# A change to a kernel

A Trainium2 kernel in Tile. Each change is traced through the code before it is run; then its result is given, and at the end why.

## The inputs

From the reference program:

~~~python
kernel_name = 'mk_seq_postln_d1_jaxref_r4_233e1b'
_drawn_inputs = setup_inputs
def setup_inputs(seed: int=0):
    np.random.seed(seed)
    _w = jnp.asarray
    def _L0_attn_setup():
        import jax, jax.numpy as jnp
        import numpy as np
        D_MODEL = 512
        HEADS = 16
        HEAD_DIM = D_MODEL // HEADS
        key = jax.random.key(seed)
        k1, k2, k3 = jax.random.split(key, 3)
        B, S = (1, 512)
        x = jax.random.normal(k1, (B, S, D_MODEL), dtype=jnp.float32)
        Wqkv_w = jax.random.normal(k2, (D_MODEL + 2 * HEAD_DIM, D_MODEL), dtype=jnp.float32) * D_MODEL ** (-0.5)
        Wqkv_b = jnp.zeros((D_MODEL + 2 * HEAD_DIM,), dtype=jnp.float32)
        out_w = jax.random.normal(k3, (D_MODEL, D_MODEL), dtype=jnp.float32) * D_MODEL ** (-0.5)
        out_b = jnp.zeros((D_MODEL,), dtype=jnp.float32)
        return {'x': x, 'Wqkv_w': Wqkv_w, 'Wqkv_b': Wqkv_b, 'out_w': out_w, 'out_b': out_b}
    _L0_attn_in = _L0_attn_setup()
    def _L0_ffn_setup():
        import jax, jax.numpy as jnp
        import numpy as np
        B, S, D, E, FF, TOPK = (4, 512, 512, 8, 128, 2)
        key = jax.random.key(seed)
        k0, k1, k2, k3, k4 = jax.random.split(key, 5)
        x = jax.random.normal(k0, (B, S, D), dtype=jnp.float32)
        router_w = jax.random.normal(k1, (E, D), dtype=jnp.float32) * 0.02
        w1 = jax.random.normal(k2, (E, D, FF), dtype=jnp.float32) * 0.02
        w2 = jax.random.normal(k3, (E, FF, D), dtype=jnp.float32) * 0.02
        w3 = jax.random.normal(k4, (E, D, FF), dtype=jnp.float32) * 0.02
        return {'x': x, 'router_w': router_w, 'w1': w1, 'w2': w2, 'w3': w3}
    _L0_ffn_in = _L0_ffn_setup()
    _d = {'L0_attn_x': _L0_attn_in['x'], 'L0_attn_Wqkv_w': _L0_attn_in['Wqkv_w'], 'L0_attn_Wqkv_b': _L0_attn_in['Wqkv_b'], 'L0_attn_out_w': _L0_attn_in['out_w'], 'L0_attn_out_b': _L0_attn_in['out_b'], 'L0_ffn_router_w': _L0_ffn_in['router_w'], 'L0_ffn_w1': _L0_ffn_in['w1'], 'L0_ffn_w2': _L0_ffn_in['w2'], 'L0_ffn_w3': _L0_ffn_in['w3']}
    _x0 = _d['L0_attn_x']
    _d['L0_attn_x'] = jax.random.normal(jax.random.fold_in(jax.random.key(seed), 1), (2, 2048, 512), dtype=_x0.dtype)
    del _x0
    return _d
def setup_inputs(seed=0):
    import zlib
    import numpy as np
    out = dict(_drawn_inputs(seed))
    spreads = {'L0_attn_Wqkv_b': (0.0, 0.1), 'L0_attn_out_b': (0.0, 0.1)}
    factors = {'L0_ffn_router_w': 3.723, 'L0_ffn_w1': 3.29, 'L0_ffn_w2': 3.215, 'L0_ffn_w3': 3.214}
    for name, (base, spread) in spreads.items():
        noise = np.random.default_rng([zlib.crc32(name.encode()), seed]).standard_normal(out[name].shape)
        drawn = base * np.exp(spread * noise) if base else spread * noise
        out[name] = jnp.asarray(drawn.astype(out[name].dtype))
    for name, factor in factors.items():
        out[name] = (out[name] * factor).astype(out[name].dtype)
    return out
~~~

## The kernel

This version passes the check below. Parts that the changes do not touch are left out, as marked.

~~~python
import math
from collections import deque
from contextlib import ExitStack
import concourse.bass as bass
import concourse.tile as tile
from concourse import mybir
from concourse._compat import with_exitstack
from concourse.masks import make_identity
F32 = mybir.dt.float32
BF16 = mybir.dt.bfloat16
U32 = mybir.dt.uint32
I32 = mybir.dt.int32
AF = mybir.ActivationFunctionType
ALU = mybir.AluOpType
AX = mybir.AxisListType
PSUM = bass.MemoryType.PSUM
P = 128
HD = 32
NG = 4
TG = 4
# ... lines 21 to 26 stand in the diff
    ctx: ExitStack,
    tc: tile.TileContext,
    x: bass.AP,
    wqkv: bass.AP,
    bqkv: bass.AP,
    wout: bass.AP,
    bout: bass.AP,
    wrouter: bass.AP,
    w1: bass.AP,
    w2: bass.AP,
    w3: bass.AP,
    out: bass.AP,
):
    nc = tc.nc
    B, S, D = x.shape
    E, _, FF = w1.shape
    NHH = D // P
    NDC = D // P
    GPB = S // GT
    NGRP = B * GPB
    NT = NGRP * TG
    TPB = GPB * TG
    EB = 4
    scale = 1.0 / math.sqrt(HD)
    const = ctx.enter_context(tc.tile_pool(name="const", bufs=1))
    wts = ctx.enter_context(tc.tile_pool(name="wts", bufs=1))
    def quad(g):
        return slice(g * HD, (g + 1) * HD)
    def mm(*args, **kwargs):
        return tc.keep_in_program_order(nc.tensor.matmul(*args, **kwargs))
    def tr(*args):
        return tc.keep_in_program_order(nc.tensor.transpose(*args))
    ident = const.tile([P, P], F32, name="ident")
    make_identity(nc, ident)
    ident_b = const.tile([P, P], BF16, name="ident_b")
    nc.vector.tensor_copy(ident_b, ident)
# ... lines 63 to 81 stand in the diff
    iota_e = const.tile([P, TG, E], F32, name="iota_e")
    nc.gpsimd.iota(
        iota_e, pattern=[[0, TG], [1, E]], base=0, channel_multiplier=0,
        allow_small_or_imprecise_dtypes=True,
    )
    neg_half = const.tile([P, TG], F32, name="neg_half")
    nc.vector.memset(neg_half, -0.5)
    fine = const.tile([P, NT, D // HD], F32, name="fine")
    bq_sb = const.tile([P, NHH], F32, name="bq_sb")
    bkv_sb = const.tile([P, 1], F32, name="bkv_sb")
    bo_sb = const.tile([P, D], F32, name="bo_sb")
    wqT = wts.tile([P, NDC, D], F32, name="wqT")
    wkvT = wts.tile([P, NDC, NG, HD], F32, name="wkvT")
    woT = wts.tile([P, NHH, D], F32, name="woT")
    wrT = wts.tile([P, NDC, E], F32, name="wrT")
    w1_sb = wts.tile([P, NDC, E, FF], BF16, name="w1_sb")
    w3_sb = wts.tile([P, NDC, E, FF], BF16, name="w3_sb")
    w2_sb = wts.tile([P, E, D], BF16, name="w2_sb")
    def run(full):
# ... lines 101 to 163 stand in the diff
                for dc in range(NDC):
                    nc.gpsimd.dma_start(
                        w_sb[:, dc, :, :],
                        w[:, dc * P : (dc + 1) * P, :].rearrange("e p f -> p e f"),
                    )
            nc.gpsimd.dma_start(w2_sb, w2.rearrange("e p d -> p e d"))
        kT, v, qTs = {}, {}, {}
        def project(G, xt):
            st = {}
            def turn(t):
                if t == 0:
                    st["xT"] = grp.tile([P, NDC, GT], F32, tag="xT", name="xT", bufs=1)
                p_t = bank()
                for dc in range(NDC):
                    tr(p_t[:, dc * P : (dc + 1) * P], xt[:, t, dc * P : (dc + 1) * P], ident)
                nc.scalar.copy(
                    st["xT"][:, :, t * P : (t + 1) * P],
# ... lines 181 to 196 stand in the diff
                    kT_g[: last.start, :], p_kv[: last.start, :], AF.Identity,
                    bias=bkv_sb[: last.start, :],
                )
                nc.scalar.activation(
                    vT[last, :], p_kv[last, :], AF.Identity, bias=bkv_sb[last, :]
                )
                nc.vector.tensor_scalar(
                    kT_g[last, :], p_kv[:HD, :], bkv_sb[:HD, :], None, ALU.add
                )
                st["vT"] = vT
            def values():
                last = quad(NG - 1)
                p_v = bank()
                for t in range(TG):
                    tr(
                        p_v[:, t * HD : (t + 1) * HD], st["vT"][last, t * P : (t + 1) * P],
                        ident[last, last],
                    )
# ... lines 215 to 300 stand in the diff
            nc.vector.bn_aggr(mv, s)
        def normalize(o, y, mv):
            r = sml.tile([P, 2], F32, tag="r", name="r")
            nc.vector.tensor_scalar(r[:, 1:2], mv[:, 1:2], EPS, None, ALU.add)
            nc.gpsimd.tensor_tensor(r[:, 0:1], r[:, 1:2], neg_half[:, 0:1], ALU.pow)
            nc.vector.tensor_scalar(r[:, 1:2], mv[:, 0:1], r[:, 0:1], -1.0, ALU.mult, ALU.mult)
            nc.scalar.activation(o, y, AF.Identity, bias=r[:, 1:2], scale=r[:, 0:1])
        x1s = {}
        def after(T, acc, c_sb, xt):
            G, t = divmod(T, TG)
            st = {}
            def sums():
                p_l = bank(F32, (P, NHH, P))
                for g in range(NG):
                    mm(p_l[quad(g), :, :], ones, acc[:, g, :, :], start=True, stop=True)
                lT = att.tile([P, D // HD, HD], F32, tag="lT", name="lT", bufs=1)
                nc.vector.transpose(
                    lT.rearrange("p a b -> p (a b)"), p_l.rearrange("p h k -> p (h k)")
                )
                nc.vector.tensor_scalar(fine[:, T, :], lT[:, :, 0], LIMIT, None, ALU.is_le)
                rl = sml.tile([P, D // HD], F32, tag="rl", name="rl")
                nc.vector.reciprocal(rl, lT[:, :, 0])
                nc.vector.tensor_copy(lT, rl[:, :, None].to_broadcast([P, D // HD, HD]))
                rT = att.tile([P, D], F32, tag="rT", name="rT", bufs=1)
                nc.vector.transpose(rT, lT.rearrange("p a b -> p (a b)"))
# ... lines 326 to 338 stand in the diff
                nc.vector.tensor_add(y, p_o, xt[:, t, :])
# ... lines 340 to 352 stand in the diff
                p_t = bank()
                for dc in range(NDC):
                    tr(p_t[:, dc * P : (dc + 1) * P], x1[:, t, dc * P : (dc + 1) * P], ident)
                x1T = ffn.tile([P, NDC, P], F32, tag="x1T", name="x1T")
                nc.scalar.copy(x1T, p_t.rearrange("p (c k) -> p c k", c=NDC))
                nc.gpsimd.tensor_copy(st["x1b"][:, :, t * P : (t + 1) * P], x1T)
                st["x1T", t] = x1T
            def score(t):
                p_r = bank()
                for dc in range(NDC):
                    mm(
                        p_r[:, :E], st["x1T", t][:, dc, :], wrT[:, dc, :],
                        start=(dc == 0), stop=(dc == NDC - 1),
# ... lines 366 to 418 stand in the diff
                    tr(p_t[:, e, :], st["h", t][:, e, :], ident_b)
# ... lines 420 to 575 stand in the diff
        name="pck", bufs=1, space=PSUM
    ) as pck:
        worst = chk.tile([P, 1], F32, name="worst")
        nc.vector.tensor_reduce(worst, fine, AX.XY, ALU.min)
        p_w = pck.tile([1, P], F32, name="p_w")
        tr(p_w, worst, ident)
        low = chk.tile([1, 1], F32, name="low")
        nc.vector.tensor_reduce(low, p_w, AX.X, ALU.min)
        bad = chk.tile([1, 1], I32, name="bad")
        nc.vector.tensor_scalar(bad, low, -1.0, 1.0, ALU.mult, ALU.add)
        flag = nc.values_load(bad, min_val=0, max_val=1, skip_runtime_bounds_check_because="it is 1 less a flag that is 0 or 1")
    with tc.If(flag):
        run(True)
_INS = [
    'L0_attn_x', 'L0_attn_Wqkv_w', 'L0_attn_Wqkv_b', 'L0_attn_out_w', 'L0_attn_out_b',
    'L0_ffn_router_w', 'L0_ffn_w1', 'L0_ffn_w2', 'L0_ffn_w3',
]
def kernel(**inputs):
# ... lines 594 to 600 left out
    for name in _INS:
        a = _np.ascontiguousarray(inputs[name])
        arrays[f"in_{name}_dram"] = a
        args.append(
            nc.dram_tensor(
                f"in_{name}_dram", a.shape, _mybir.dt.from_np(a.dtype), kind="ExternalInput"
# ... lines 607 to 609 left out
    args.append(nc.dram_tensor("out_0_dram", shape, F32, kind="ExternalOutput").ap())
# ... lines 611 to 614 left out
~~~

## The check

Each version is built for the chip and then run in the instruction-level simulator with its race detector on. The run must end, and the outputs must be finite and agree with the reference within bounds. A version can fail by a data race, a semaphore race, a deadlock, NaN or inf, wrong values, a read of memory that it has not written, or a refusal by the build. The simulator fills memory that was never written with NaN and refuses most reads of bytes that still belong to an earlier tile. Tile gives a tile its slot at its first write; tiles of one tag take their slots in the order in which the code first writes them, while other ready work may be reordered; a deadlock over slots is found when the kernel is built. The race detector takes semaphore waits and drains, with what follows from them, as order. Queue order serves between TensorE's matmuls and transposes, except in the row-tile case below; on another engine it does not order a compute instruction's write after an earlier compute instruction's read, whatever the distance. It also counts as data races, when nothing orders them, two engines on one PSUM bank and 32-partition quadrant, reads included; two matmuls from different row tiles of one tiling mode into one bank and quadrant; and two Pool instructions in which different Q7 cores both read or both write the same 16 partitions, the cores being counted from each operand's start partition. A wait on an engine's compute instruction covers its earlier compute instructions. Most reads of SBUF or PSUM bytes last written under another tensor's name are refused, padding included.

## Change 1, to the kernel above

~~~diff
--- before.py
+++ after.py
@@ -21,6 +21,10 @@
 GT = TG * P
 MASKED = -1.0e30
 EPS = 1e-5
+NSH = 4
+LEAD = 4
+X1B = 3
+HB = 2
 LIMIT = 1.0e20
 @with_exitstack
 def mqa_postln_moe_postln(
@@ -63,19 +67,17 @@
     ones = const.tile([P, HD], F32, name="ones")
     nc.vector.memset(ones, 1.0)
     mask_qk = const.tile([P, NHH, P], BF16, name="mask_qk")
-    mask_kq = const.tile([P, NHH, P], BF16, name="mask_kq")
-    for m, step, ch in ((mask_qk, -1, 1), (mask_kq, 1, -1)):
-        nc.gpsimd.memset(m, 0.0)
-        nc.gpsimd.affine_select(
-            out=m, in_=m, compare_op=ALU.is_ge, fill=MASKED, base=0,
-            pattern=[[0, NHH], [step, P]], channel_multiplier=ch,
-        )
+    nc.gpsimd.memset(mask_qk, 0.0)
+    nc.gpsimd.affine_select(
+        out=mask_qk, in_=mask_qk, compare_op=ALU.is_ge, fill=MASKED, base=0,
+        pattern=[[0, NHH], [-1, P]], channel_multiplier=1,
+    )
     neg = const.tile([P, P], BF16, name="neg")
     nc.vector.memset(neg, 0.0)
     for g in range(NG):
         nc.vector.memset(neg[g * HD : g * HD + 2, :], -1.0)
     shifts = []
-    for i in range(2):
+    for i in range(NSH):
         sh = const.tile([P, NHH, NG, HD], BF16, name=f"shift{i}")
         nc.vector.memset(sh, 0.0)
         shifts.append(sh)
@@ -101,63 +103,87 @@
         es = ExitStack()
         kvp = es.enter_context(tc.tile_pool(name="kv", bufs=GPB + 1))
         grp = es.enter_context(tc.tile_pool(name="grp", bufs=2))
-        x1p = es.enter_context(tc.tile_pool(name="x1p", bufs=3))
+        x1p = es.enter_context(tc.tile_pool(name="x1p", bufs=X1B))
         att = es.enter_context(tc.tile_pool(name="att", bufs=2))
         ptp = es.enter_context(tc.tile_pool(name="pt", bufs=3))
         ffn = es.enter_context(tc.tile_pool(name="ffn", bufs=2))
         sml = es.enter_context(tc.tile_pool(name="sml", bufs=4))
-        psc = es.enter_context(tc.tile_pool(name="psc", bufs=2, space=PSUM))
+        psc = es.enter_context(tc.tile_pool(name="psc", bufs=1, space=PSUM))
         psa = es.enter_context(tc.tile_pool(name="psa", bufs=1, space=PSUM))
         psm = es.enter_context(tc.tile_pool(name="psm", bufs=3, space=PSUM))
-        def pair():
-            return psc.tile([P, 2, NHH, P], F32, tag="sc", name="sc")
+        def four_banks():
+            return psc.tile([P, NG, NHH, P], F32, tag="sc", name="sc")
         def bank(dtype=F32, shape=(P, 512)):
             return psm.tile(list(shape), dtype, tag="m", name="m")
+        threads = []
+        clock = [0.0]
+        count = [0]
+        def put(due, steps, wait=0.0):
+            threads.append([due, count[0], clock[0] + wait, deque(steps)])
+            count[0] += 1
+            threads.sort(key=lambda th: th[:2])
+        def take(th):
+            us, _, f = th[3].popleft()
+            clock[0] = max(clock[0], th[2])
+            f()
+            clock[0] += us
+            if th[3]:
+                th[2] = clock[0] + th[3][0][1]
+            else:
+                threads[:] = [o for o in threads if o is not th]
+            return us
+        def ready():
+            for th in threads:
+                if th[2] <= clock[0]:
+                    return th
+            return None
         def load_x(G):
             b, gi = divmod(G, GPB)
             xt = grp.tile([P, TG, D], F32, tag="x", name="xt")
-            nc.sync.dma_start(
-                xt, x[b, gi * GT : (gi + 1) * GT, :].rearrange("(t p) d -> p t d", p=P)
-            )
+            for t in range(TG):
+                s0 = gi * GT + t * P
+                nc.sync.dma_start(xt[:, t, :], x[b, s0 : s0 + P, :])
             return xt
-        def prep_weights():
-            wq_n = grp.tile([P, NHH, D], F32, tag="qT", name="wq_n")
-            wkv_n = ffn.tile([2 * HD, D], F32, tag="a", name="wkv_n")
-            wo_n = grp.tile([P, NHH, D], F32, tag="qT", name="wo_n")
-            wr_n = ffn.tile([E, D], F32, tag="a", name="wr_n")
-            nc.scalar.dma_start(wkv_n, wqkv[D:, :])
-            nc.scalar.dma_start(wq_n, wqkv[:D, :].rearrange("(h p) d -> p h d", p=P))
+        nat = {}
+        def load_weights():
+            nat["wkv"] = ffn.tile([2 * HD, D], F32, tag="a", name="wkv_n")
+            nat["wq"] = grp.tile([P, NHH, D], F32, tag="qT", name="wq_n")
+            nat["wo"] = grp.tile([P, NHH, D], F32, tag="qT", name="wo_n")
+            nat["wr"] = ffn.tile([E, D], F32, tag="a", name="wr_n")
+            nc.scalar.dma_start(nat["wkv"], wqkv[D:, :])
+            nc.scalar.dma_start(nat["wq"], wqkv[:D, :].rearrange("(h p) d -> p h d", p=P))
             with nc.allow_non_contiguous_dma(reason="a few hundred bias elements"):
-                nc.scalar.dma_start(bq_sb, bqkv[:D].rearrange("(h p) -> p h", p=P))
                 for g in range(NG):
                     lo = D + (HD if g == NG - 1 else 0)
                     nc.scalar.dma_start(
                         bkv_sb[quad(g), :], bqkv[lo : lo + HD].rearrange("(p o) -> p o", o=1)
                     )
-            nc.scalar.dma_start(bo_sb, bout.partition_broadcast(P))
-            nc.scalar.dma_start(wo_n, wout.rearrange("(h p) d -> p h d", p=P))
-            nc.scalar.dma_start(wr_n, wrouter)
+                nc.scalar.dma_start(bq_sb, bqkv[:D].rearrange("(h p) -> p h", p=P))
+        def load_weights_2():
+            nc.sync.dma_start(bo_sb, bout.partition_broadcast(P))
+            nc.sync.dma_start(nat["wo"], wout.rearrange("(h p) d -> p h d", p=P))
+            nc.sync.dma_start(nat["wr"], wrouter)
+        def turn_kv():
             for dc in range(NDC):
-                dcs = slice(dc * P, (dc + 1) * P)
                 t = bank()
-                tr(t[:, : 2 * HD], wkv_n[:, dcs], ident[: 2 * HD, : 2 * HD])
+                tr(
+                    t[:, : 2 * HD], nat["wkv"][:, dc * P : (dc + 1) * P],
+                    ident[: 2 * HD, : 2 * HD],
+                )
                 nc.vector.tensor_copy(
                     wkvT[:, dc, : NG - 1, :],
                     t[:, None, :HD].to_broadcast([P, NG - 1, HD]),
                 )
                 nc.vector.tensor_copy(wkvT[:, dc, NG - 1, :], t[:, HD : 2 * HD])
-            for dst, src in ((wqT, wq_n), (woT, wo_n)):
-                for dc in range(NDC):
-                    t = bank()
-                    for hh in range(NHH):
-                        tr(
-                            t[:, hh * P : (hh + 1) * P],
-                            src[:, hh, dc * P : (dc + 1) * P], ident,
-                        )
-                    nc.vector.tensor_copy(dst[:, dc, :], t)
+        def turn_w(dst, src, dc):
+            t = bank()
+            for hh in range(NHH):
+                tr(t[:, hh * P : (hh + 1) * P], src[:, hh, dc * P : (dc + 1) * P], ident)
+            nc.vector.tensor_copy(dst[:, dc, :], t)
+        def turn_wr():
             t = bank()
             for dc in range(NDC):
-                tr(t[:, dc * E : (dc + 1) * E], wr_n[:, dc * P : (dc + 1) * P], ident[:E, :E])
+                tr(t[:, dc * E : (dc + 1) * E], nat["wr"][:, dc * P : (dc + 1) * P], ident[:E, :E])
             nc.vector.tensor_copy(wrT, t[:, : NDC * E].rearrange("p (c e) -> p c e", c=NDC))
         def load_experts():
             for w_sb, w in ((w1_sb, w1), (w3_sb, w3)):
@@ -181,16 +207,19 @@
                     p_t.rearrange("p (c k) -> p c k", c=NDC),
                 )
                 nc.gpsimd.tensor_add(xt[:, t, :], xt[:, t, :], bo_sb)
-            def keys():
+            def keys(dc):
+                if dc == 0:
+                    st["p"] = bank()
+                p_kv = st["p"]
+                mm(
+                    p_kv, wkvT[:, dc, :, :].rearrange("p g d -> p (g d)"), st["xT"][:, dc, :],
+                    start=(dc == 0), stop=(dc == NDC - 1),
+                )
+                if dc < NDC - 1:
+                    return
                 kT_g = kvp.tile([P, GT], F32, tag="kT", name="kT_g")
                 v_g = kvp.tile([P, TG, HD], F32, tag="v", name="v_g")
                 kT[G], v[G] = kT_g, v_g
-                p_kv = bank()
-                for dc in range(NDC):
-                    mm(
-                        p_kv, wkvT[:, dc, :, :].rearrange("p g d -> p (g d)"), st["xT"][:, dc, :],
-                        start=(dc == 0), stop=(dc == NDC - 1),
-                    )
                 last = quad(NG - 1)
                 vT = grp.tile([P, GT], F32, tag="vT", name="vT", bufs=1)
                 nc.scalar.activation(
@@ -215,86 +244,88 @@
                 nc.vector.tensor_copy(
                     v[G], p_v[:, : TG * HD].rearrange("p (t d) -> p t d", t=TG)
                 )
-            def queries(hh):
-                if hh == 0:
+            def queries(hh, dc):
+                if hh == 0 and dc == 0:
                     qTs[G] = grp.tile([P, TG, NHH, P], F32, tag="qT", name="qT")
-                p_q = bank()
-                for dc in range(NDC):
-                    mm(
-                        p_q, wqT[:, dc, hh * P : (hh + 1) * P], st["xT"][:, dc, :],
-                        start=(dc == 0), stop=(dc == NDC - 1),
-                    )
-                nc.scalar.activation(
-                    qTs[G][:, :, hh, :], p_q.rearrange("p (t k) -> p t k", t=TG),
-                    AF.Identity, bias=bq_sb[:, hh : hh + 1],
-                )
-            items = [(0.5, lambda t=t: turn(t)) for t in range(TG)]
-            items += [(3.4, keys)]
-            items += [(3.4, lambda hh=hh: queries(hh)) for hh in range(NHH)]
-            items += [(0.4, values)]
-            return items
-        def shift_steps(T):
+                if dc == 0:
+                    st["p"] = bank()
+                mm(
+                    st["p"], wqT[:, dc, hh * P : (hh + 1) * P], st["xT"][:, dc, :],
+                    start=(dc == 0), stop=(dc == NDC - 1),
+                )
+                if dc == NDC - 1:
+                    nc.scalar.activation(
+                        qTs[G][:, :, hh, :], st["p"].rearrange("p (t k) -> p t k", t=TG),
+                        AF.Identity, bias=bq_sb[:, hh : hh + 1],
+                    )
+            steps = [(0.5, 0.0, lambda t=t: turn(t)) for t in range(TG)]
+            steps += [
+                (0.86, 2.5 if dc == 0 else 0.0, lambda dc=dc: keys(dc)) for dc in range(NDC)
+            ]
+            for hh in range(NHH):
+                steps += [(0.86, 0.0, lambda hh=hh, dc=dc: queries(hh, dc)) for dc in range(NDC)]
+            steps += [(0.4, 0.0, values)]
+            return steps
+        shTs = {}
+        pmaxs = {}
+        def shift_parts(T):
             G, t = divmod(T, TG)
             b, gi = divmod(G, GPB)
-            qT = qTs[G]
-            n = 1 + (gi + t if full else 0)
-            st = {}
-            def first():
-                st["pmax"] = att.tile([P, NHH, NG, GPB - 1 + TG], F32, tag="pmax", name="pmax")
             def tile_max(kt, i):
-                ps = [pair() for _ in range(2)]
+                qT = qTs[G]
+                if i == 0:
+                    pmaxs[T] = att.tile([P, NHH, NG, GPB - 1 + TG], F32, tag="pmax", name="pmax")
+                ps = four_banks()
                 diag = kt == t
                 if diag:
                     for g in range(NG):
-                        mm(ps[g // 2][:, g % 2, :, :], ident_b, mask_qk, start=True, stop=False)
+                        mm(ps[:, g, :, :], ident_b, mask_qk, start=True, stop=False)
                 for hh in range(NHH):
                     for g in range(NG):
                         mm(
-                            ps[g // 2][:, g % 2, hh, :], qT[quad(g), t, hh, :],
+                            ps[:, g, hh, :], qT[quad(g), t, hh, :],
                             kT[G][quad(g), kt * P : (kt + 1) * P],
                             start=not diag, stop=not diag or hh == NHH - 1,
                         )
-                for g2 in range(2):
-                    nc.vector.tensor_reduce(
-                        st["pmax"][:, :, 2 * g2 : 2 * g2 + 2, i].rearrange("p h g -> p g h"),
-                        ps[g2], AX.X, ALU.max,
-                    )
+                nc.vector.tensor_reduce(
+                    pmaxs[T][:, :, :, i].rearrange("p h g -> p g h"), ps, AX.X, ALU.max
+                )
             def group_max(c, hh, i):
-                ps = [pair() for _ in range(2)]
+                qT = qTs[G]
+                ps = four_banks()
                 for g in range(NG):
                     mm(
-                        ps[g // 2][:, g % 2, :, :].rearrange("p h k -> p (h k)"),
+                        ps[:, g, :, :].rearrange("p h k -> p (h k)"),
                         qT[quad(g), t, hh, :], kT[b * GPB + c][quad(g), :],
                         start=True, stop=True,
                     )
-                for g2 in range(2):
-                    nc.vector.tensor_reduce(
-                        st["pmax"][:, hh, 2 * g2 : 2 * g2 + 2, i],
-                        ps[g2].rearrange("p g h k -> p g (h k)"), AX.X, ALU.max,
-                    )
-            def parts():
-                mx = sml.tile([P, NHH, NG], F32, tag="mx", name="mx")
-                nc.vector.tensor_reduce(mx, st["pmax"][:, :, :, :n], AX.X, ALU.max)
-                sh = shifts[T % 2]
-                nc.vector.tensor_copy(sh[:, :, :, 0], mx)
-                nc.vector.tensor_sub(sh[:, :, :, 1], mx, sh[:, :, :, 0])
-            def turned():
-                sh = shifts[T % 2]
-                p_t = bank(BF16, (P, NHH, P))
-                for hh in range(NHH):
-                    tr(p_t[:, hh, :], sh[:, hh, :, :].rearrange("p g d -> p (g d)"), ident_b)
-                shT = att.tile([P, NHH, P], BF16, tag="shT", name="shT")
-                nc.vector.tensor_copy(shT, p_t)
-                shTs[T] = shT
-            steps = [first, lambda: tile_max(t, 0)]
+                nc.vector.tensor_reduce(
+                    pmaxs[T][:, hh, :, i], ps.rearrange("p g h k -> p g (h k)"), AX.X, ALU.max
+                )
+            parts = [lambda: tile_max(t, 0)]
             if full:
-                steps += [lambda kt=kt: tile_max(kt, 1 + kt) for kt in range(t)]
-                steps += [
+                parts += [lambda kt=kt: tile_max(kt, 1 + kt) for kt in range(t)]
+                parts += [
                     lambda c=c, hh=hh: group_max(c, hh, 1 + t + c)
                     for c in range(gi) for hh in range(NHH)
                 ]
-            return steps + [parts], turned
-        shTs = {}
+            return parts
+        def shift_split(T):
+            G, t = divmod(T, TG)
+            n = 1 + (G % GPB + t if full else 0)
+            mx = sml.tile([P, NHH, NG], F32, tag="mx", name="mx")
+            nc.vector.tensor_reduce(mx, pmaxs.pop(T)[:, :, :, :n], AX.X, ALU.max)
+            sh = shifts[T % NSH]
+            nc.vector.tensor_copy(sh[:, :, :, 0], mx)
+            nc.vector.tensor_sub(sh[:, :, :, 1], mx, sh[:, :, :, 0])
+        def shift_turn(T):
+            sh = shifts[T % NSH]
+            p_t = bank(BF16, (P, NHH, P))
+            for hh in range(NHH):
+                tr(p_t[:, hh, :], sh[:, hh, :, :].rearrange("p g d -> p (g d)"), ident_b)
+            shT = att.tile([P, NHH, P], BF16, tag="shT", name="shT", bufs=NSH)
+            nc.vector.tensor_copy(shT, p_t)
+            shTs[T] = shT
         def moments(y, mv):
             s = sml.tile([P, 6], F32, tag="st", name="st")
             nc.vector.bn_stats(s, y)
@@ -326,13 +357,16 @@
                 ctxT = att.tile([P, NHH, P], F32, tag="ctxT", name="ctxT", bufs=1)
                 nc.vector.tensor_mul(ctxT.rearrange("p h k -> p (h k)"), c_sb, rT)
                 st["ctxT"] = ctxT
-            def project_out():
-                p_o = bank()
-                for hh in range(NHH):
-                    mm(
-                        p_o, st["ctxT"][:, hh, :], woT[:, hh, :],
-                        start=(hh == 0), stop=(hh == NHH - 1),
-                    )
+            def project_out(hh):
+                if hh == 0:
+                    st["p"] = bank()
+                p_o = st["p"]
+                mm(
+                    p_o, st["ctxT"][:, hh, :], woT[:, hh, :],
+                    start=(hh == 0), stop=(hh == NHH - 1),
+                )
+                if hh < NHH - 1:
+                    return
                 if t == 0:
                     x1s[G] = x1p.tile([P, TG, D], F32, tag="x1", name="x1")
                 y = x1s[G][:, t, :]
@@ -340,13 +374,26 @@
                 mv = sml.tile([P, 2], F32, tag="mv", name="mv")
                 moments(y, mv)
                 normalize(y, y, mv)
-            return [(0.9, sums), (3.4, project_out)]
-        def experts(G):
+                if t == TG - 1 and G + 2 < NGRP:
+                    xts[G + 2] = load_x(G + 2)
+                    put(where["q", (G + 2) * TG], project(G + 2, xts[G + 2]), wait=8.0)
+                last = G == NGRP - 1
+                if last or t == TG - 1:
+                    put(
+                        start_of((G + X1B) * TG),
+                        experts(G, [t] if last else list(range(TG))), wait=7.0,
+                    )
+            return [(1.0, 0.0, sums)] + [
+                (0.86, 8.0 if hh == 0 else 0.0, lambda hh=hh: project_out(hh))
+                for hh in range(NHH)
+            ]
+        def experts(G, ts):
             b, gi = divmod(G, GPB)
             x1 = x1s[G]
+            n = len(ts)
             st = {}
             def route(t):
-                if t == 0:
+                if t == ts[0]:
                     st["x1b"] = ffn.tile([P, NDC, GT], BF16, tag="x1b", name="x1b", bufs=1)
                     st["top"] = sml.tile([P, TG, 8], F32, tag="top", name="top")
                     st["idx"] = sml.tile([P, TG, 8], U32, tag="idx", name="idx")
@@ -366,53 +413,60 @@
                     )
                 sc = sml.tile([P, E], F32, tag="sc", name="sc")
                 nc.vector.tensor_copy(sc, p_r[:, :E])
-                nc.vector.max(st["top"][:, t, :], sc)
-                nc.vector.max_index(st["idx"][:, t, :], st["top"][:, t, :], sc)
-                if t == TG - 1:
+                i = t - ts[0]
+                nc.vector.max(st["top"][:, i, :], sc)
+                nc.vector.max_index(st["idx"][:, i, :], st["top"][:, i, :], sc)
+                if t == ts[-1]:
                     gates()
             def gates():
                 top, idx = st["top"], st["idx"]
                 w = sml.tile([P, 2, TG], F32, tag="w", name="w")
                 den = sml.tile([P, TG], F32, tag="den", name="den")
-                nc.vector.tensor_sub(den, top[:, :, 1], top[:, :, 0])
-                nc.scalar.activation(w[:, 1, :], den, AF.Exp)
-                nc.vector.tensor_scalar(den, w[:, 1, :], 1.0, 2.0, ALU.add, ALU.mult)
-                nc.vector.reciprocal(w[:, 0, :], den)
-                nc.vector.tensor_mul(w[:, 1, :], w[:, 1, :], w[:, 0, :])
+                nc.vector.tensor_sub(den[:, :n], top[:, :n, 1], top[:, :n, 0])
+                nc.scalar.activation(w[:, 1, :n], den[:, :n], AF.Exp)
+                nc.vector.tensor_scalar(den[:, :n], w[:, 1, :n], 1.0, 2.0, ALU.add, ALU.mult)
+                nc.vector.reciprocal(w[:, 0, :n], den[:, :n])
+                nc.vector.tensor_mul(w[:, 1, :n], w[:, 1, :n], w[:, 0, :n])
                 idf = sml.tile([P, TG, 2], F32, tag="idf", name="idf")
-                nc.vector.tensor_copy(idf, idx[:, :, :2])
+                nc.vector.tensor_copy(idf[:, :n, :], idx[:, :n, :2])
                 gs = []
                 for i in range(2):
                     gt = sml.tile([P, TG, E], F32, tag=f"gate{i}", name="gt")
                     nc.vector.tensor_tensor(
-                        gt, iota_e, idf[:, :, i : i + 1].to_broadcast([P, TG, E]), ALU.is_equal
-                    )
-                    nc.vector.tensor_mul(gt, gt, w[:, i, :, None].to_broadcast([P, TG, E]))
+                        gt[:, :n, :], iota_e[:, :n, :],
+                        idf[:, :n, i : i + 1].to_broadcast([P, n, E]), ALU.is_equal,
+                    )
+                    nc.vector.tensor_mul(
+                        gt[:, :n, :], gt[:, :n, :],
+                        w[:, i, :n, None].to_broadcast([P, n, E]),
+                    )
                     gs.append(gt)
-                nc.vector.tensor_add(gs[0], gs[0], gs[1])
+                nc.vector.tensor_add(gs[0][:, :n, :], gs[0][:, :n, :], gs[1][:, :n, :])
                 st["gate"] = gs[0]
-            def up(t, j):
-                if j == 0:
-                    st["h", t] = ffn.tile([P, E, FF], BF16, tag="h", name="h", bufs=1)
+            def up(t, j, i):
+                if j == 0 and i == 0:
+                    st["h", t] = ffn.tile([P, E, FF], BF16, tag="h", name="h", bufs=HB)
                 es_ = slice(j * EB, (j + 1) * EB)
-                p1, p3 = bank(), bank()
-                for p_h, w_sb in ((p1, w1_sb), (p3, w3_sb)):
-                    for dc in range(NDC):
-                        mm(
-                            p_h, st["x1b"][:, dc, t * P : (t + 1) * P],
-                            w_sb[:, dc, es_, :].rearrange("p e f -> p (e f)"),
-                            start=(dc == 0), stop=(dc == NDC - 1),
-                        )
-                a = ffn.tile([P, EB, FF], F32, tag="a", name="a")
-                af = a.rearrange("p e f -> p (e f)")
-                nc.scalar.activation(af, p1, AF.Tanh, scale=0.5)
-                nc.vector.scalar_tensor_tensor(af, af, 1.0, p1, ALU.add, ALU.mult)
-                nc.gpsimd.tensor_mul(
-                    a, a, st["gate"][:, t, es_, None].to_broadcast([P, EB, FF])
-                )
-                nc.vector.tensor_mul(
-                    st["h", t][:, es_, :].rearrange("p e f -> p (e f)"), p3, af
-                )
+                p_h = st["p", i] = bank()
+                for dc in range(NDC):
+                    mm(
+                        p_h, st["x1b"][:, dc, t * P : (t + 1) * P],
+                        (w1_sb, w3_sb)[i][:, dc, es_, :].rearrange("p e f -> p (e f)"),
+                        start=(dc == 0), stop=(dc == NDC - 1),
+                    )
+                if i == 0:
+                    a = st["a"] = ffn.tile([P, EB, FF], F32, tag="a", name="a")
+                    af = a.rearrange("p e f -> p (e f)")
+                    nc.scalar.activation(af, p_h, AF.Tanh, scale=0.5)
+                    nc.vector.scalar_tensor_tensor(af, af, 1.0, p_h, ALU.add, ALU.mult)
+                    nc.gpsimd.tensor_mul(
+                        a, a, st["gate"][:, t - ts[0], es_, None].to_broadcast([P, EB, FF])
+                    )
+                else:
+                    nc.vector.tensor_mul(
+                        st["h", t][:, es_, :].rearrange("p e f -> p (e f)"), p_h,
+                        st["a"].rearrange("p e f -> p (e f)"),
+                    )
             def turn(t):
                 p_t = bank(BF16, (P, E, P))
                 for e in range(E):
@@ -420,156 +474,180 @@
                 hT = ffn.tile([P, E, P], BF16, tag="hT", name="hT")
                 nc.scalar.copy(hT, p_t)
                 st["hT", t] = hT
-            def down(t):
-                p_y = bank()
-                for e in range(E):
+            def down(t, j):
+                if j == 0:
+                    st["p_y"] = bank()
+                p_y = st["p_y"]
+                for e in range(j * EB, (j + 1) * EB):
                     mm(p_y, st["hT", t][:, e, :], w2_sb[:, e, :], start=(e == 0), stop=(e == E - 1))
-                y = ffn.tile([P, D], F32, tag="y", name="y")
-                nc.vector.tensor_add(y, p_y, x1[:, t, :])
+                if j == 0:
+                    return
+                y = x1[:, t, :]
+                nc.vector.tensor_add(y, p_y, y)
                 mv = sml.tile([P, 2], F32, tag="mv", name="mv")
                 moments(y, mv)
                 normalize(y, y, mv)
                 s0 = gi * GT + t * P
                 nc.sync.dma_start(out[b, s0 : s0 + P, :], y)
-            items = []
-            for t in range(TG + 1):
-                if t < TG:
-                    items.append((0.5, lambda t=t: route(t)))
-                if t:
-                    items.append((0.9, lambda t=t: score(t - 1)))
-            for t in range(TG + 1):
-                if t < TG:
-                    items.append((1.7, lambda t=t: up(t, 0)))
-                if t:
-                    items.append((0.5, lambda t=t: turn(t - 1)))
-                if t < TG:
-                    items.append((1.7, lambda t=t: up(t, 1)))
-                if t:
-                    items.append((1.7, lambda t=t: down(t - 1)))
-            return items
-        def attend(T, shT, between):
+            steps = []
+            for i in range(n + 1):
+                if i < n:
+                    steps.append((0.5, 0.0, lambda t=ts[i]: route(t)))
+                if i:
+                    steps.append((1.0, 3.0 if i == n else 0.0, lambda t=ts[i - 1]: score(t)))
+            for i in range(n + 1):
+                t, u = ts[min(i, n - 1)], ts[i - 1]
+                if i < n:
+                    steps += [(0.86, 0.0, lambda t=t, k=k: up(t, 0, k)) for k in range(2)]
+                if i:
+                    steps.append((0.5, 8.0 if i == n else 0.0, lambda t=u: turn(t)))
+                if i < n:
+                    steps += [(0.86, 0.0, lambda t=t, k=k: up(t, 1, k)) for k in range(2)]
+                if i:
+                    steps += [
+                        (0.86, 3.0 if i == n and k == 0 else 0.0, lambda t=u, k=k: down(t, k))
+                        for k in range(2)
+                    ]
+            return steps
+        accs, css = {}, {}
+        def scores(T, kt):
             G, t = divmod(T, TG)
             b, gi = divmod(G, GPB)
-            nk = gi * TG + t + 1
-            qT = qTs[G]
-            cs = psa.tile([P, NHH, P], F32, tag="cs", name="cs")
-            st = {"acc": None}
-            def scores(kt):
-                Gk, tk = b * GPB + kt // TG, kt % TG
-                diag = kt == nk - 1
+            own = gi * TG + t
+            Gk, tk = b * GPB + kt // TG, kt % TG
+            qT, shT = qTs[G], shTs[T]
+            if kt == own:
+                pT = accs[T] = att.tile([P, NG, NHH, P], F32, tag="acc", name="acc")
+            else:
                 pT = ptp.tile([P, NG, NHH, P], F32, tag="pT", name="pT")
-                ps = [pair() for _ in range(2)]
-                if diag:
-                    for g in range(NG):
-                        mm(ps[g // 2][:, g % 2, :, :], ident_b, mask_kq, start=True, stop=False)
-                for g in range(NG):
-                    mm(
-                        ps[g // 2][:, g % 2, :, :], kT[Gk][quad(g), tk * P : (tk + 1) * P],
-                        qT[quad(g), t, :, :], start=not diag, stop=False,
-                    )
-                for g in range(NG):
-                    mm(
-                        ps[g // 2][:, g % 2, :, :], neg[quad(g), :], shT[quad(g), :, :],
-                        start=False, stop=True,
-                    )
-                for g2 in range(2):
-                    nc.scalar.activation(
-                        pT[:, 2 * g2 : 2 * g2 + 2, :, :], ps[g2], AF.Exp, scale=scale
-                    )
-                if kt == 0:
-                    st["acc"] = pT
-                else:
-                    first = st["acc"]
-                    if kt == 1:
-                        st["acc"] = att.tile([P, NG, NHH, P], F32, tag="acc", name="acc")
-                    nc.vector.tensor_add(st["acc"], first, pT)
-                return pT
-            def weigh(kt, pT):
-                Gk, tk = b * GPB + kt // TG, kt % TG
-                for g in range(NG):
-                    mm(
-                        cs[quad(g), :, :], v[Gk][:, tk, :], pT[:, g, :, :],
-                        start=(kt == 0), stop=(kt == nk - 1),
-                    )
-            last = None
-            for kt in range(nk):
-                pT = scores(kt)
-                between(kt, nk)
-                if last is not None:
-                    weigh(kt - 1, last)
-                last = pT
-            weigh(nk - 1, last)
-            c_sb = att.tile([P, D], F32, tag="c_sb", name="c_sb", bufs=1)
-            nc.scalar.copy(c_sb, cs.rearrange("p h k -> p (h k)"))
-            return st["acc"], c_sb
-        queue = []
-        count = [0]
-        unit = [0]
-        def put(due, items, wait=0, step=0):
-            for us, f in items:
-                queue.append((due, count[0], unit[0] + wait, us, f))
-                wait += step
-                count[0] += 1
-            queue.sort(key=lambda q: q[:2])
-        def take(any_=True):
-            i = 0
-            if not any_:
-                ready = [i for i, q in enumerate(queue) if q[2] <= unit[0]]
-                if not ready:
-                    return None
-                i = ready[0]
-            _, _, _, us, f = queue.pop(i)
+            ps = four_banks()
+            for g in range(NG):
+                mm(
+                    ps[:, g, :, :], kT[Gk][quad(g), tk * P : (tk + 1) * P],
+                    qT[quad(g), t, :, :], start=True, stop=False,
+                )
+            for g in range(NG):
+                mm(ps[:, g, :, :], neg[quad(g), :], shT[quad(g), :, :], start=False, stop=True)
+            nc.scalar.activation(pT, ps, AF.Exp, scale=scale)
+            if kt == own:
+                nc.gpsimd.affine_select(
+                    out=pT, in_=pT, compare_op=ALU.is_ge, fill=0.0, base=0,
+                    pattern=[[0, NG], [0, NHH], [1, P]], channel_multiplier=-1,
+                )
+            return pT
+        def weigh(T, kt, pT, first, final):
+            G, t = divmod(T, TG)
+            b, gi = divmod(G, GPB)
+            Gk, tk = b * GPB + kt // TG, kt % TG
+            if first:
+                css[T] = psa.tile([P, NHH, P], F32, tag="cs", name="cs")
+            for g in range(NG):
+                mm(css[T][quad(g), :, :], v[Gk][:, tk, :], pT[:, g, :, :], start=first, stop=final)
+            if kt != gi * TG + t:
+                nc.vector.tensor_add(accs[T], accs[T], pT)
+            if final:
+                c_sb = att.tile([P, D], F32, tag="c_sb", name="c_sb", bufs=1)
+                nc.scalar.copy(c_sb, css.pop(T).rearrange("p h k -> p (h k)"))
+                return c_sb
+        U = [0]
+        for T in range(NT):
+            U.append(U[-1] + T % TPB + 1)
+        at = {}
+        for T in range(NT):
+            at.setdefault(max(0, U[T] - LEAD), []).append(T)
+        events = []
+        where = {}
+        for T in range(NT):
+            own = T % TPB
+            for i, kt in enumerate([own] + list(range(own))):
+                for Tq in at.get(U[T] + i, []):
+                    where["q", Tq] = len(events)
+                    events += [("q", Tq, j) for j in range(len(shift_parts(Tq)))]
+                if i == 0:
+                    where["s", T] = len(events)
+                events.append(("s", T, kt))
+        where["s", NT] = len(events)
+        def start_of(T):
+            return where["s", min(T, NT)]
+        xts = {0: load_x(0)}
+        if not full:
+            load_weights()
+            load_weights_2()
+            turn_kv()
+        first = project(0, xts[0])
+        for _, _, f in first[: TG + NDC]:
             f()
-            return us
-        units_left = sum(T % TPB + 1 for T in range(NT))
-        work_left = NT * (0.9 + 3.4 + 0.5 + 0.9 + 3.4 + 0.5 + 1.7) + (NGRP - 1) * (
+        if not full:
+            for dc in range(NDC):
+                turn_w(wqT, nat["wq"], dc)
+            load_experts()
+        for _, _, f in first[TG + NDC :]:
+            f()
+        xts[1] = load_x(1)
+        if not full:
+            put(1, [
+                (0.9, 0.0, lambda dc=dc: turn_w(woT, nat["wo"], dc)) for dc in range(NDC)
+            ] + [(0.5, 0.0, turn_wr)])
+        put(where["q", TG], project(1, xts[1]))
+        left = NT * (1.0 + 3.4 + 0.5 + 1.0 + 3.4 + 0.5 + 1.7 + 0.3) + (NGRP - 1) * (
             0.5 * TG + 3.4 * (1 + NHH) + 0.4
         )
-        xts = {0: load_x(0)}
-        if not full:
-            prep_weights()
-            load_experts()
-        for _, f in project(0, xts[0]):
-            f()
-        steps, turned = shift_steps(0)
-        for s in steps:
-            s()
-        turned()
         debt = 0.0
-        for T in range(NT):
+        waiting = []
+        weighed = {}
+        def weigh_one():
+            _, T, kt, pT = waiting.pop(0)
+            own = T % TPB
+            k = weighed.get(T, 0)
+            weighed[T] = k + 1
+            c_sb = weigh(T, kt, pT, k == 0, k == own)
+            clock[0] += 0.96
+            if k < own:
+                return
             G, t = divmod(T, TG)
-            if t == 0 and G + 1 < NGRP:
-                xts[G + 1] = load_x(G + 1)
-                put((G + 1) * TG - 1, project(G + 1, xts[G + 1]), wait=6)
-            while queue and queue[0][0] <= T:
-                work_left -= take()
-            more = T + 1 < NT
-            steps, turned = shift_steps(T + 1) if more else ([], None)
-            done = [0]
-            def between(kt, nk):
-                nonlocal debt, units_left, work_left
-                upto = (kt + 1) * len(steps) // nk
-                for s in steps[done[0] : upto]:
-                    s()
-                done[0] = upto
-                debt += work_left / max(units_left, 1)
-                units_left -= 1
-                unit[0] += 1
-                while queue and debt > 0:
-                    us = take(False)
-                    if us is None:
-                        break
-                    debt -= us
-                    work_left -= us
-                debt = min(debt, 4.0)
-                if kt == nk - 1 and turned is not None:
-                    turned()
-            acc, c_sb = attend(T, shTs[T], between)
-            put(T + 2, after(T, acc, c_sb, xts[G]), wait=2, step=1)
-            if t == TG - 1:
-                put(T + 9, experts(G), wait=5)
-        while queue:
-            take()
+            put(start_of(T + 2), after(T, accs.pop(T), c_sb, xts[G]), wait=4.0)
+        scored = 0.0
+        for n, (kind, T, i) in enumerate(events):
+            G, t = divmod(T, TG)
+            while threads and threads[0][0] <= n:
+                left -= take(threads[0])
+            if kind == "q":
+                shift_parts(T)[i]()
+                clock[0] += 1.8 if i == 0 else 1.0
+                if n + 1 == len(events) or events[n + 1][:2] != ("q", T):
+                    shift_split(T)
+                    put(start_of(T), [(0.3, 0.0, lambda T=T: shift_turn(T))], wait=5.0)
+            else:
+                clock[0] = max(clock[0], scored + 2.2)
+                pT = scores(T, i)
+                clock[0] += 1.3
+                scored = clock[0]
+                waiting.append((n + (2 if i == T % TPB else 1), T, i, pT))
+                waiting.sort(key=lambda w: w[0])
+            rate = left / max(1, len(events) - n)
+            cum = 0.0
+            for th in threads:
+                cum += sum(s[0] for s in th[3])
+                rate = max(rate, cum / max(1, th[0] - n))
+            debt += rate
+            while debt > 0:
+                th = ready()
+                if th is None:
+                    break
+                us = take(th)
+                debt -= us
+                left -= us
+            debt = min(debt, 2.0)
+            while waiting and waiting[0][0] <= n:
+                weigh_one()
+        while waiting:
+            weigh_one()
+        while threads:
+            th = ready()
+            if th is None:
+                th = min(threads, key=lambda th: th[2])
+                clock[0] = th[2]
+            take(th)
         es.close()
     run(False)
     with tc.tile_pool(name="chk", bufs=1) as chk, tc.tile_pool(
~~~

### Trace

1. The diff, hunk by hunk.
- Constants: `NSH=4`, `LEAD=4`, `X1B=3`, `HB=2`.
- Masks: `mask_kq` is gone and there are four `shift` tiles instead of two.
- Pools: `psc` becomes one slot of `[P, NG, NHH, P]`; the thread scheduler `put/take/ready` is new.
- Weights: preparation is split, with natural copies under tags `a` and `qT`.
- `project`: keys and queries are cut into one matmul step per `dc`.
- Shifts: `shift_parts`, `shift_split` and `shift_turn`; `shT` gets 4 slots.
- `after`: `project_out(hh)` steps, which also issue `load_x`, `project` and `experts`.
- `experts(G, ts)`: slices `:n`, `up(t,j,i)`, `down(t,j)` in two steps, output in place in `x1`.
- Attention: `scores` does the diagonal tile first into `acc` with a Pool `affine_select`; `weigh` lags behind.
- Driver: an event list with deadlines.

2. PSUM space. `four_banks()` is 4·4·128·4 = 8192 B, 4 banks. `psa` has 1 and `psm` 3, which makes 8 of 8. `pck` opens after `es.close()`. This fits.

3. SBUF per partition. The constants come to 10592 B (four shifts 4096, `fine` 2048, `bo_sb` 2048, the rest 2400). `wts` is 43136, `kv` 5·2560 = 12800, `grp` 43008, `x1p` 24576. `att` is 896+16384+4096+8192 = 29568, `pt` 24576, `ffn` 20480. `sml` has 13 tags at four slots, 3456. The total is 212192 B. The Trainium skill gives about 208 KiB usable, about 212,800 B, so about 600 B remain. The removed `y` tag (4096) and `mask_kq` (1024) pay for most of the growth. It fits, narrowly.

4. Banks and row tiles. In `scores`, quadrant `g` writes `ps[:, g, :, :]`, exactly one 2 KiB bank per row tile. The `neg` matmul of the same `g` follows in that bank with `start=False`. `group_max` also keeps one `g` per bank. In `scores` and `group_max` different row tiles never share a bank, and the single `tensor_reduce` or `activation` over four banks is ordered by tile dependencies. In `scores` Pool touches only `pT`, in SBUF, never PSUM.

5. Causality without `mask_kq`. The `affine_select` keeps elements with q − k ≥ 0 (`[1, P]`, multiplier −1) on a tile laid out key by query, and fills 0. Could `Exp` overflow on masked keys first? Scaled scores have a spread near 1, so a masked key exceeds its row's shift by perhaps 8, and exp(8) is finite. The fill replaces it. `accs[T]` is read by `weigh` and `sums` only after the select. The order own tile, then 0..own−1, has `first` at k=0 and `final` at k=own. The own tile is due n+2 and the next tile, at n+1, is also due n+2; the sort is stable, so own is weighed first. `tensor_add` is skipped for own because it is already the accumulator. The sums are right.

6. Events, first trips. U = 0,1,3,6,10. With LEAD 4, tiles 0, 1, 2 have their maxima at unit 0, tile 3 at unit 2, tile 4 at unit 6. In the first run, events 0-2 are q, 3 is s(0,0), 4 is s(1,1), 5 is q(3), 6 is s(1,0). `shift_turn(0)` is due 3 and forced there at the latest. Is `shifts[T % 4]` overwritten before its transpose? Split T+4 comes at U[T+4]−4, never before start U[T]. At the batch change, U16=136 and U20=146, so q(20) is at 142, after 136. `shT(T+4)` likewise follows the last score of T: U19−4=138 is past U16=136 for T=15. Closed.

7. Slots of `acc` (2). Tile T+2 starts at `start_of(T+2)`, where `after(T)` is forced. Has it been put by then? T=15's last event n is due n+1, and T=17 starts at n+2 or later; T=16, scored at m, is weighed at m+2, before T=18. `pT` (3 slots): event n−1 is weighed after scores n, so at most two are open. `c_sb` (1 slot): `sums(T)` waits 4 and precedes the next final weigh where rows are longer. At row 3 five q events may intervene in the full run, but `sums(T)` does not depend on the later copy, so it can still be scheduled.

8. Slots of `x`, `qT`, `kv`, `x1`. `load_x(G+2)` is issued after the last read of group G's `xt`. `wq_n` and `wo_n` fill `qT`; `qTs[0]` follows all `turn_w(wqT)`, and `project(1)` has a later deadline than the `woT` thread (due 1). `project(5)` reuses kT[0] only after T=15 has been scored. `x1s[G+3]` follows `experts(G)`, due `start_of((G+3)*TG)`. `project(G+2)` is put before its deadline: `after(4G+3)` is due at U[4G+5], and for G=3 that is 137 against q(20) at 142. Closed.

9. New names and reads. `shift_parts` takes `qTs[G]` inside the lambdas, so building the event list reads nothing. `top` and `idx` are filled at `i = t - ts[0]` and read only to `:n`; `w`, `den`, `idf` and gates are likewise sliced, so the one-tile experts of the last group read no unwritten bytes. `where`, `start_of` and `xts` exist before the closures run. `down` writes `x1[:, t, :]` in place after its last other reader, and the DMA reads the normalized result.

10. Slots of `m` (3), the riskiest place. Keys, queries, `project_out` and `down` hold a bank across steps, and PE order is pinned by `keep_in_program_order`. A fourth bank written while three are held would be a cycle. No step inside a hold has a wait: 8.0 is at `hh == 0`, 2.5 at `dc == 0`, 3.0 at `k == 0`. A holder is therefore always ready and yields only to an earlier deadline.

11. How deep can this nest? Holders: one `experts` in `down`, one `project`, one `after`; two `after` threads do not both hold, since the earlier one is ready first. Three held banks plus a `shift_turn` or a `sums` would need four. This requires `project` to become ready exactly between the two `down` steps, then `project_out` inside an accumulation, then a turn inside that. Each window is short (0.86 µs of work, widened when debt is spent). The code does not forbid it; the schedule is deterministic, but the full count is too long to run by hand. It remains a possible fault.

12. One-slot `x1b`, `lT` and `ctxT` may be requested early by a later thread. The blocked Pool or Vector write does not hold back the earlier thread's matmuls, so the slot is freed.

13. Weighing. Data, masks, slots and space close. SBUF is narrow. The one open fault is a four-deep bank nest, a deadlock at build, possible but needing three coincidences. The riskiest closed access is the in-place select on `acc`, closed because `weigh` and `sums` read it only after the select. The forecast is a pass, with deadlock as the main alternative.

Verdict before the run: it passes the check (chance of passing: 69 in 100).

### Result

The version passed the check. It also gave the right result on a Trainium2 chip.

## Why change 1 passed

A near version deadlocked:

~~~text
DeadlockException: Deadlock detected!
Tile xt_1628 (needed by I-1629, InstDMACopy from kernel.py::145) is waiting for a slot of tag 'x' of pool 'grp' (bufs=2); all of that tag's slots are held by xt_273, xt_805.
If the tiles on a line above must be live at the same time, raise bufs= for their tag or give some of them another tag.
  line 689, in kernel: with _tile.TileContext(nc) as tc:
~~~

From that version to this one:

~~~diff
--- before.py
+++ after.py
@@ -375,4 +375,7 @@
                 moments(y, mv)
                 normalize(y, y, mv)
+                if t == TG - 1 and G + 2 < NGRP:
+                    xts[G + 2] = load_x(G + 2)
+                    put(where["q", (G + 2) * TG], project(G + 2, xts[G + 2]), wait=8.0)
                 last = G == NGRP - 1
                 if last or t == TG - 1:
@@ -616,7 +619,4 @@
                     put(start_of(T), [(0.3, 0.0, lambda T=T: shift_turn(T))], wait=5.0)
             else:
-                if i == T % TPB and t == 0 and 0 < G < NGRP - 1:
-                    xts[G + 1] = load_x(G + 1)
-                    put(where["q", (G + 1) * TG], project(G + 1, xts[G + 1]), wait=20.0)
                 clock[0] = max(clock[0], scored + 2.2)
                 pT = scores(T, i)
~~~

The easiest place to break was tag `x`, which lives in `grp` with `bufs=2`, while each group's `xt` is read twice, far apart. `project(G)` reads it early, and `nc.vector.tensor_add(y, p_o, xt[:, t, :])` reads it last, in `project_out` of the group's fourth tile.

The passing version issues `xts[G + 2] = load_x(G + 2)` in that same final step, under `if t == TG - 1 and G + 2 < NGRP`, after the add. In code order every reader of group G's `xt` therefore precedes the write that needs its slot.

The near version loaded `xts[G + 1]` at the first score event of group G. Groups 0 and 1 were loaded up front, so its first such load is at G=1, for group 2, and the next at G=2, for group 3. At each of them the last tile of group G-1 is not yet fully weighed, so its `after`, with the last read of that group's `xt`, has not been put.

The message fits: `xt_1628` waits while `xt_273` and `xt_805` hold both slots; likely these are groups 3, 1 and 2 of the first run, since the tiles and instructions written from the load of group 1 to that of group 2 count to 532, which is 805 less 273. The load at G=1, as early in its group, then did get its slot. It does not print the rest of the cycle. Likely `project(3)`'s transposes were put ahead of group 1's remaining `project_out` matmuls, and `tc.keep_in_program_order` pins that order.

The rule on slots comes from the message and the check's statement.

The trace in hindsight. The forecast was right. Step 8 decided it: "`load_x(G+2)` is issued after the last read of group G's `xt`" is the line that separates this version from the deadlocked one. Its deadline figures, 137 against 142, recount correctly, as does the SBUF total of 212192 B.



Step 5's margin of "perhaps 8" and step 12's claim about blocked Pool and Vector writes were guesses. The result settles both as harmless for this build. It also settles the doubt of steps 10 and 11: the build found no cycle over the three `m` banks, though no printed line forbids the four-deep nest. Step 13 named the `acc` select as riskiest, while the nearest real failure lay on tag `x`.

To carry over. When a prefetch into a two-slot tag is moved in a hand-ordered schedule, find the last reader of the tile whose slot it takes, and check whether that read is issued before the new load and before ordered TensorE work that depends on it.
